# Graph network layer: filtered edge messages scatter-added to nodes, then output projection

A Trainium2 kernel in raw Bass, and a series of changes to it. Each change is traced through the code, then its result is given.

The kernel projects node features into `xw_parts`, then walks the edges in chunks of 512, and a flag selects a hybrid path or a general path. In the hybrid path every engine runs its own software-pipelined `step(u, k)` over the same steps: SP loads rows, PE makes the products, ACT and DVE evacuate and combine them, and the Pool queue scatter-adds the sums to DRAM. Chunks listed in `ON_PE` skip the scatter; their messages are binned on PE in eight jobs through `binned_ps` and `binned`, and dense products then add them into `accT`. The first turns and the last are unrolled with a known `u`, and the turns between run in a `Fori` with a symbolic one. Semaphores written by hand order all of it; most of those in the loop count chunks, jobs or DMA completions.

## The inputs

The reference program's inputs, by name, type and shape:

~~~text
x: float32 [6250, 128]
src: int32 [200000]
dst: int32 [200000]
edge_attr_20: float32 [200000, 20]
edge_weight1: float32 [200000, 1]
L0_gnn_W_in: float32 [128, 128]
L0_gnn_W_f1: float32 [20, 128]
L0_gnn_b_f1: float32 [128]
L0_gnn_W_f2: float32 [128, 128]
L0_gnn_b_f2: float32 [128]
L0_gnn_W_o1: float32 [128, 128]
L0_gnn_b_o1: float32 [128]
L0_gnn_W_o2: float32 [128, 128]
L0_gnn_b_o2: float32 [128]
~~~

## The kernel

This version passes the check below. Parts that the changes do not touch are left out, as marked.

~~~python
from contextlib import ExitStack
import math
import concourse.bass as bass
from concourse import mybir
P = 128
T = 4
CE = P * T
W = 42
KW = 3 * W
U = 12
ON_PE = (5, 11)
BINS = 16
CAP = 64
FIRST_PEELED = 3
def gnn_kernel(nc, x, src, dst, edge_attr, cutoff, W_in, W_f1, b_f1, W_f2, b_f2, W_o1, b_o1, W_o2, b_o2, out):
    fp32, bf16, fp16, i32, i16 = (mybir.dt.float32, mybir.dt.bfloat16, mybir.dt.float16, mybir.dt.int32, mybir.dt.int16)
    ALU, ACT, AX = mybir.AluOpType, mybir.ActivationFunctionType, mybir.AxisListType
    N, F = x.shape
    E, RBF = edge_attr.shape
    NCH = -(-E // CE)
    TAIL = E - CE
    REPEATED = (NCH - 1) * CE - TAIL
    assert REPEATED % T == 0 and REPEATED // T in (0, 32, 48, 64, 96) and F == P
    G = -(-NCH // P)
    rows_of = [min(P, NCH - g * P) for g in range(G)]
    NB = -(-N // P)
    NLAST = N - (NB - 1) * P
    NQ = -(-NB // 4)
    EB = 3
    NPC = -(-NB // EB)
    assert NLAST == P or (NB % 4 == 1 and NB % EB == 1)
    ACC_ROWS = -(-(N + P) // (10 * P)) * 10 * P
    LN2 = math.log(2.0)
    NU = NCH // U
    NPE = NU * len(ON_PE)
    NL = NB * P // BINS
    JT = BINS * CAP // P
    PC = 3 * F + 2
    assert NU >= FIRST_PEELED + 2 and NL <= 512 and NPE % 8 == 0
    acc = [nc.dram_tensor(f"acc{t}", (ACC_ROWS, F), fp32, kind="Internal").ap() for t in range(T)]
    xw_parts = nc.dram_tensor("xw_parts", (3, N, F), fp32, kind="Internal").ap()
    src_rows = nc.dram_tensor("src_rows", (NCH, CE), i16, kind="Internal").ap()
    dst_rows = nc.dram_tensor("dst_rows", (NCH, CE), bf16, kind="Internal").ap()
    ctx = ExitStack()
    with ctx:
        def sb(name, shape, dt=fp32):
            return ctx.enter_context(nc.sbuf_tensor(name, shape, dt))
        def sem(name):
            return ctx.enter_context(nc.semaphore(name))
        def high_half(words):
            return words.bitcast(bf16).rearrange("p (n two) -> p n two", two=2)[:, :, 1]
# ... lines 52 to 62 left out
        KA = T * RBF
# ... lines 64 to 105 left out
        ZB = 10
        assert ACC_ROWS // P % ZB == 0
        NZ = ACC_ROWS // P // ZB
# ... lines 109 to 146 left out
        ps_all = ctx.enter_context(nc.psum_tensor("ps", [P, 8, 512], fp32))
# ... lines 148 to 238 left out
        def quad(q):
            b = range(4 * q, min(4 * q + 4, NB))
            return b, (NLAST if b[-1] == NB - 1 and NLAST < P else P)
        def piece(q):
            return range(EB * q, min(EB * q + EB, NB))
        def stores_until(q_end, h):
            return len(range(h, q_end, 2))
        x_pieces = [range(k * NB // 4, (k + 1) * NB // 4) for k in range(4)]
        quads_stored = [len(range(h, NQ, 2)) for h in range(2)]
        ndma = sum(1 for g in range(G) if min(rows_of[g], NCH - 1 - g * P) > 0) + 1
        def known(c):
            return type(c) is int
        def on_pe(u, k):
            return k % U in ON_PE and (not known(u) or 0 <= u * U + k < NU * U)
        def exists(u, k):
            return not known(u) or 0 <= u * U + k < NCH
        def pool_chunk(u, k):
            return exists(u, k) and not on_pe(u, k)
        def pe_until(u, k):
            if known(u):
                return sum(1 for c in range(min(u * U + k + 1, NU * U)) if c % U in ON_PE)
            q, r = divmod(k, U)
            return (u + q) * len(ON_PE) + sum(1 for n in ON_PE if n <= r)
        def pool_until(u, k):
            if known(u):
                return max(0, min(u * U + k + 1, NCH)) - pe_until(u, k)
            q, r = divmod(k, U)
            return (u + q) * (U - len(ON_PE)) + (r + 1 - sum(1 for n in ON_PE if n <= r))
        def wait(eng, semaphore, value):
            if not known(value) or value > 0:
                eng.wait_ge(semaphore, value)
        def after(eng, semaphore, u, k):
            wait(eng, semaphore, u * U + k + 1)
        def after_slot(eng, semaphores, u, k):
            if not known(u) or u * U + k >= 0:
                wait(eng, semaphores[k % 4], (u * (U // 4) + k // 4 + 1) * 16)
        def src_rows_until(u, k):
            if known(u):
                return sum(1 for c in range(k % 4, u * U + k + 1, 4) if c % U not in ON_PE or c >= NU * U)
            q, r = divmod(k, U)
            ours = [n for n in range(k % 4, U, 4) if n not in ON_PE]
            return (u + q) * len(ours) + sum(1 for n in ours if n <= r)
        BINNED_AT = {4: (0,), 5: (1, 2), 6: (3, 4), 7: (5, 6), 8: (7,)}
        def binnings(u, k):
            jobs = []
            for off in sorted(BINNED_AT, reverse=True):
                if (k - off) % U in ON_PE and on_pe(u, k - off):
                    jobs += [(u, k - off, j) for j in BINNED_AT[off]]
            return jobs
        def dense_job(u, k):
            j = (k - 4) % U
            v = (k - 4 - j) // U - 1
            if j >= JT or known(u) and not 0 <= u + v < NU:
                return None
            return u + v, j
        def hybrid_steps(eng, step):
            for k in (-2, -1):
                step(0, k)
            for u in range(FIRST_PEELED):
                for k in range(U):
                    step(u, k)
            with eng.Fori(0, NU - FIRST_PEELED - 1) as turn:
                for k in range(U):
                    step(turn + FIRST_PEELED, k)
            for c in range((NU - 1) * U, max(NCH + 1, NU * U + 4 + JT)):
                step(c // U, c % U)
        def general_steps(eng, step):
            turns = (NCH - 2 - 6) // 4
            for i in range(-2, 6):
                step(i, i % 4)
            with eng.Fori(0, turns) as turn:
                for j in range(4):
                    step(turn * 4 + (6 + j), (6 + j) % 4)
            for i in range(6 + turns * 4, NCH + 1):
                step(i, i % 4)
        def there(c):
            return not known(c) or 0 <= c < NCH
        def past(eng, semaphore, c, per=1):
            if not known(c) or c >= 0:
                eng.wait_ge(semaphore, c * per + per)
        def past_slot(eng, semaphores, c, slot, dmas=1):
            if not known(c) or c >= 0:
                eng.wait_ge(semaphores[slot], (c - slot) * (4 * dmas) + 16 * dmas)
        def both(eng, value_of, hybrid, general):
            eng.wait_ge(s_flag, 1)
            flag = value_of()
            with eng.If(flag == 1):
                hybrid()
            with eng.Else():
                general()
        block = ctx.enter_context(nc.Block())
        @block.sync
        def _(sp):
            def load_nodes(k):
                b = x_pieces[k]
                whole = b if b[-1] < NB - 1 or NLAST == P else b[:-1]
                sp.dma_start(xs[:, whole[0]:whole[-1] + 1, :],
                             x[whole[0] * P:(whole[-1] + 1) * P, :].rearrange("(b p) f -> p b f", p=P)).then_inc(s_xs[k], 16)
                if len(whole) < len(b):
                    sp.dma_start(xs[0:NLAST, NB - 1, :], x[(NB - 1) * P:N, :]).then_inc(s_xs[k], 16)
# ... lines 339 to 356 left out
            def clear(t, k):
                sp.dma_start(acc[t].rearrange("(k p r) f -> k p (r f)", p=P, r=ZB)[k], zeros).then_inc(s_accz, 16)
# ... lines 359 to 361 left out
            def store_rows(semaphore, a, tile):
                for g in range(G):
                    sp.wait_ge(semaphore, g + 1)
                    sp.dma_start(a[g * P:g * P + rows_of[g], :], tile[0:rows_of[g], g, :]).then_inc(s_rows, 16)
# ... lines 366 to 374 left out
            for q in range(NQ):
# ... lines 376 to 381 left out
                if q == 8:
                    store_rows(s_rel, dst_rows, dst_rel)
            assert early + NQ >= len(clears) and NQ > 8
            sp.wait_ge(s_rows, 16 * 2 * G)
            def after_parts():
                for h in range(2):
                    sp.wait_ge(s_parts[h], 16 * 3 * quads_stored[h])
            def edge_rows(c):
                if known(c) and c == NCH - 1:
                    return edge_attr[TAIL:E, :]
                return edge_attr[bass.ds(c * CE, CE), :]
            def hybrid_loads():
                def step(u, k):
                    n, slot = k + 2, (k + 2) % 4
                    if exists(u, n):
                        c = u * U + n
                        after(sp, s_aTp, u, n - 4)
                        sp.sem_inc(s_sp_go, 1)
                        sp.dma_start(attr[:, slot, :], edge_rows(c).rearrange("(p t) k -> p (t k)", t=T)).then_inc(s_attr[slot], 16)
                        after(sp, s_oh, u, n - 4)
                        sp.sem_inc(s_sp_go, 1)
                        sp.dma_start(dst_b[:, slot, :], dst_rows[bass.ds(c, 1), :].to_broadcast([P, CE])).then_inc(s_dstb[slot], 16)
                    if pool_chunk(u, n):
                        wait(sp, s_first, pool_until(u, n - 4))
                        sp.sem_inc(s_sp_go, 1)
                        sp.dma_start(src_b[:, slot, :], src_rows[bass.ds(u * U + n, 1), :].to_broadcast([P, CE])).then_inc(s_srcb[slot], 16)
                    n, slot = k + 1, (k + 1) % 4
                    if exists(u, n):
                        base = sp.value_load(base_row[0:1, bass.ds(u * U + n, 1)], min_val=0, max_val=N - W)
                        after(sp, s_xgp, u, n - 4)
                        sp.sem_inc(s_sp_go, 1)
                        if known(u) and u * U + n == 0:
                            after_parts()
                        sp.dma_start(xwin[0:KW, slot, :], xw_parts[:, bass.ds(base, W), :]).then_inc(s_xwin[slot], 16)
                hybrid_steps(sp, step)
                for t in range(T):
                    sp.wait_ge(s_scat[t], 16 * pool_until(NU, NCH))
            def general_loads():
                after_parts()
                def step(i, m):
                    c, slot = i + 2, (m + 2) % 4
                    if there(c):
                        past(sp, s_aTp, c - 4)
                        sp.dma_start(attr[:, slot, :], edge_rows(c).rearrange("(p t) k -> p (t k)", t=T)).then_inc(s_attr[slot], 16)
                        past(sp, s_first, c - 4)
                        sp.sem_inc(s_sp_go, 1)
                        sp.dma_start(src_b[:, slot, :], src_rows[bass.ds(c, 1), :].to_broadcast([P, CE])).then_inc(s_srcb[slot], 16)
                        past_slot(sp, s_gath, c - 4, slot, T)
                        sp.sem_inc(s_sp_go, 1)
                        ends = dst[TAIL:E] if known(c) and c == NCH - 1 else dst[bass.ds(c * CE, CE)]
                        sp.dma_start(dst_now[:, slot, :], ends.rearrange("(p t) -> p t", t=T)).then_inc(s_dnow[slot], 16)
                general_steps(sp, step)
                for t in range(T):
                    sp.wait_ge(s_scat[t], 16 * NCH)
            sp.wait_ge(s_base, 1)
            both(sp, lambda: sp.value_load(in_order[0:1, 0:1], min_val=0, max_val=1), hybrid_loads, general_loads)
# ... lines 438 to 445 left out
        def _(pool):
# ... lines 447 to 454 left out
            def to_float(k, g):
                return nc.gpsimd.tensor_copy(chunk_f[0:rows_of[g], k, g, :], chunk_i[0:rows_of[g], k, g, :])
            def to_16_bits(k, g):
                return nc.gpsimd.tensor_copy(src_16[0:rows_of[g], g, :].rearrange("c (t p) -> c p t", t=T),
                                             chunk_i[0:rows_of[g], k, g, :].rearrange("c (p t) -> c p t", t=T))
# ... lines 460 to 468 left out
            def scatter(t, slot):
                pool.sem_inc(s_go, 1)
                nc.gpsimd.indirect_dma_start(
                    out=acc[t], out_offset=bass.IndirectOffsetOnAxis(ap=target[:, slot, t:t + 1], axis=0),
                    in_=summed[:, slot, t * F:(t + 1) * F], in_offset=None,
                    compute_op=ALU.add).then_inc(s_scat[t], 16)
            def hybrid_scatters():
                def step(u, k):
                    n = k - 1
                    if pool_chunk(u, n):
                        wait(pool, s_idx, pool_until(u, n))
                        wait(pool, s_s, pool_until(u, n))
                        for t in range(T):
                            wait(pool, s_scat[t], 16 * (pool_until(u, n) - 1))
                            scatter(t, n % 4)
                hybrid_steps(pool, step)
# ... lines 485 to 487 left out
                def step(i, m):
                    c, slot = i + 1, (m + 1) % 4
                    if there(c):
                        past(pool, s_xg, c - 4)
                        past_slot(pool, s_dnow, c, slot)
                        pool.sem_inc(s_go, 1)
                        for t in range(T):
                            nc.gpsimd.indirect_dma_start(
                                out=gathered[:, slot, t, :], out_offset=None, in_=xw_parts[0],
                                in_offset=bass.IndirectOffsetOnAxis(ap=dst_now[:, slot, t:t + 1], axis=0)).then_inc(s_gath[slot], 16)
                    c, slot = i - 1, (m - 1) % 4
                    if there(c):
                        past(pool, s_idx, c)
                        past(pool, s_s, c)
                        for t in range(T):
                            past(pool, s_scat[t], c - 1, 16)
                            scatter(t, slot)
# ... lines 505 to 522 left out
        def _(act):
# ... lines 524 to 532 left out
            def column(j):
                n, g = divmod(j, G)
                r = rows_of[g]
                act.wait_ge(s_colps, j + 1)
                nc.scalar.activation((src_col, cut_col)[n][:, g * P:g * P + r, :],
                                     ps[4 + j % 2][:, 0:T * r].rearrange("p (t c) -> p c t", t=T), ACT.Copy).then_inc(s_col, 1)
            act.wait_ge(s_var, 1)
            nc.scalar.activation(std[:, :], std[:, :], ACT.Sqrt).then_inc(s_std, 1)
# ... lines 541 to 543 left out
            def relu(q):
                blocks, last = quad(q)
                w = (len(blocks) - 1) * P + last
                act.wait_ge(s_tr, q + 1)
                if q >= 2:
                    act.wait_ge(s_xw, q - 1)
                nc.scalar.activation(hT[:, q % 2, 0:w], ps[q % 2][:, 0:w], ACT.Relu).then_inc(s_hT, 1)
            def whole(q):
                blocks, last = quad(q)
                n = len(blocks)
                r = P if n > 1 else last
                act.wait_ge(s_xw, q + 1)
                if q >= 2:
                    act.wait_ge(s_parts[q % 2], 16 * 3 * (q // 2))
                nc.scalar.activation(parts[0:r, q % 2, 0, 0:n, :], ps[2 + q % 2][0:r, 0:n * F].rearrange("p (b f) -> p b f", f=F),
                                     ACT.Copy).then_inc(s_part[0], 1)
            for q in range(NQ + 1):
                if q < NQ:
                    relu(q)
                if q >= 1:
                    whole(q - 1)
            def softplus(z, a, steps, value):
                nc.scalar.activation(a, z, ACT.Abs).then_inc(steps[0], 1)
                act.wait_ge(steps[0], value)
                nc.scalar.activation(a, a, ACT.Exp, scale=-1.0).then_inc(steps[1], 1)
                act.wait_ge(steps[1], value)
                nc.scalar.activation(a, a, ACT.Ln, bias=1.0).then_inc(steps[2], 1)
            def take_binned(u, n, j):
                kk = pe_until(u, n) - 1
                h = ON_PE.index(n % U)
                q = n // U
                wait(act, s_binps, kk * JT + j + 1)
                wait(act, s_dense, (u + q - 1) * JT + j + 1)
                nc.scalar.activation(binned[:, h, j, :], binned_ps[:, 0:PC], ACT.Copy).then_inc(s_binned, 1)
            def hybrid_evacuations():
                def step(u, k):
                    n = k + 2
                    if exists(u, n):
                        after(act, s_aTp, u, n)
                        after(act, s_hp, u, n - 2)
                        nc.scalar.activation(attrT[0:KA, n % 2, :], attrT_ps[0:KA, n % 2 * P:n % 2 * P + P], ACT.Copy).then_inc(s_aT, 1)
                    jobs = binnings(u, k)
                    n = k + 1
                    if exists(u, n):
                        after(act, s_hp, u, n)
                        after(act, s_h, u, n - 2)
                        softplus(hidden_ps, hidden_exp[:, n % 2, :], (s_size, s_exp, s_log), u * U + n + 1)
                    for job in jobs[:1]:
                        take_binned(*job)
                    n = k
                    if exists(u, n):
                        after(act, s_xgp, u, n)
                        after(act, s_msg, u, n - 2)
                        for t in range(T):
                            last = nc.scalar.activation(xg[:, n % 2, t * F:(t + 1) * F], ps[3][:, t * F:(t + 1) * F], ACT.Copy,
                                                        scale=cut_col[:, bass.ds(u * U + n, 1), t])
                        last.then_inc(s_xg, 1)
                    for job in jobs[1:]:
                        take_binned(*job)
                    n = k - 1
                    if pool_chunk(u, n):
                        wait(act, s_sp, pool_until(u, n))
                        for t in range(T):
                            wait(act, s_scat[t], 16 * pool_until(u, n - 4))
                        nc.scalar.activation(summed[:, n % 4, :], ps[4][:, :], ACT.Copy).then_inc(s_s, 1)
                hybrid_steps(act, step)
            def general_evacuations():
                def step(i, m):
                    c = i + 2
                    if there(c):
                        past(act, s_aTp, c)
                        past(act, s_hp, c - 2)
                        nc.scalar.activation(attrT[0:KA, m % 2, :], attrT_ps[0:KA, m % 2 * P:m % 2 * P + P], ACT.Copy).then_inc(s_aT, 1)
                    c, odd = i + 1, (m + 1) % 2
                    if there(c):
                        past(act, s_hp, c)
                        past(act, s_h, c - 2)
                        softplus(hidden_ps, hidden_exp[:, odd, :], (s_size, s_exp, s_log), c + 1)
                    c, slot, odd = i, m, m % 2
                    if there(c):
                        past_slot(act, s_gath, c, slot, T)
                        past(act, s_msg, c - 2)
                        for t in range(T):
                            last = nc.scalar.activation(xg[:, odd, t * F:(t + 1) * F], gathered[:, slot, t, :], ACT.Copy,
                                                        scale=cut_col[:, bass.ds(c, 1), t])
                        last.then_inc(s_xg, 1)
                    c, slot = i - 1, (m - 1) % 4
                    if there(c):
                        past(act, s_sp, c)
                        for t in range(T):
                            past(act, s_scat[t], c - 4, 16)
                        nc.scalar.activation(summed[:, slot, :], ps[4][:, :], ACT.Copy).then_inc(s_s, 1)
                general_steps(act, step)
            act.wait_ge(s_ones, 1)
# ... lines 638 to 654 left out
        def _(dve):
            chain = [0]
            def link(ins):
                chain[0] += 1
                ins.then_inc(s_chain, 1)
                dve.wait_ge(s_chain, chain[0])
            V = nc.vector
# ... lines 662 to 677 left out
            for k, blocks in enumerate(x_pieces):
                dve.wait_ge(s_xs[k], 32 if k == 3 and NLAST < P else 16)
                for b in blocks:
                    r = P if b < NB - 1 else NLAST
# ... lines 682 to 706 left out
            def normalize(q):
                for b in quad(q)[0]:
                    r = P if b < NB - 1 else NLAST
                    last = V.tensor_scalar(normed[0:r, b, :], xs[0:r, b, :], meanvar[0:r, b, 0:1], rstd[0:r, b:b + 1],
                                           ALU.subtract, ALU.mult)
                last.then_inc(s_norm, 1)
            def less_high(q, k):
                blocks, last = quad(q)
                n = len(blocks)
                r = P if n > 1 else last
                dve.wait_ge(s_part[k], q + 1)
                words = parts[0:r, q % 2, k, 0:n, :].rearrange("p b f -> p (b f)")
                V.tensor_tensor(parts[0:r, q % 2, k + 1, 0:n, :].rearrange("p b f -> p (b f)"), words, high_half(words),
                                ALU.subtract).then_inc(s_part[k + 1], 1)
# ... lines 721 to 746 left out
            def bases():
                dve.wait_ge(s_bps, 1)
                V.tensor_copy(base_row[0:1, 0:NCH], ps[6][0:1, 0:NCH]).then_inc(s_base, 1)
                link(V.tensor_reduce(widest[0:1, 0:1], ps[7][0:1, 0:NCH], AX.X, ALU.max))
            def bins():
# ... lines 752 to 778 left out
            def flag():
                dve.wait_ge(s_rank, 2 * T)
                V.scalar_tensor_tensor(place_col[:, :, :].rearrange("p n t -> p t n"), bin_f[:, :, :].rearrange("p n t -> p t n"), float(CAP),
                                       rank[:, :, :], ALU.mult, ALU.add)
                V.tensor_reduce(rank_max[:, :], rank[:, :, :].rearrange("p t n -> p (t n)"), AX.X, ALU.max).then_inc(s_rmax, 1)
                dve.wait_ge(s_rmps, 1)
                link(V.tensor_reduce(widest[0:1, 1:2], ps[7][0:1, 0:P], AX.X, ALU.max))
# ... lines 786 to 810 left out
            if REPEATED:
                V.memset(cut_col[0:REPEATED // T, NCH - 1, :], 0.0).then_inc(s_cut, 1)
            def duplicates(c, slot, same_half):
                V.tensor_tensor(same_half.rearrange("p (t e) -> p t e", t=T),
                                src_b[:, slot, :].rearrange("p (t e) -> p t e", t=T),
                                src_col[:, bass.ds(c, 1), :].rearrange("p o t -> p (o t)").unsqueeze(2).to_broadcast([P, T, P]),
                                ALU.is_equal).then_inc(s_same, 1)
                for t in range(T):
                    last = V.scalar_tensor_tensor(same_earlier[:, t * P:(t + 1) * P], src_b[:, slot, t * P:(t + 1) * P],
                                                  src_col[:, bass.ds(c, 1), t], earlier[:, :],
                                                  ALU.is_equal, ALU.mult, accum_out=n_earlier[:, slot, t:t + 1])
                last.then_inc(s_first, 1)
            def move(slot):
                V.tensor_scalar(moved[:, slot, :], n_earlier[:, slot, :], 0.0, spare_row[:, 0:1], ALU.is_gt, ALU.mult).then_inc(s_moved, 1)
            def aim(c, slot):
                V.tensor_tensor(target[:, slot, :], moved[:, slot, :], src_col[:, bass.ds(c, 1), :].rearrange("p o t -> p (o t)"),
                                ALU.max).then_inc(s_idx, 1)
            def combine(odd):
                V.scalar_tensor_tensor(hidden[:, odd, :], hidden_ps, 0.0, hidden_exp[:, odd, :], ALU.max, ALU.add).then_inc(s_h, 1)
            def hybrid_work():
                def places(u, n, tiles):
                    kk = pe_until(u, n) - 1
                    h = ON_PE.index(n % U)
                    if tiles[0] == 0:
                        wait(dve, s_binps, (kk - 1) * JT)
                    for t in tiles:
                        V.tensor_scalar(place[:, h, t, :], counting[:, :], place_col[:, bass.ds(kk, 1), t], None,
                                        ALU.is_equal).then_inc(s_place, 1)
                def step(u, k):
                    n = k + 1
                    if exists(u, n):
                        after_slot(dve, s_dstb, u, n)
                        after(dve, s_xgp, u, n - 2)
                        V.tensor_scalar(onehot[0:KW, n % 2, :], dst_b[0:KW, n % 4, :], row_in_window[0:KW, 0:1], None,
                                        ALU.is_equal).then_inc(s_oh, 1)
                        after(dve, s_log, u, n)
                        after(dve, s_fp, u, n - 1 - 1)
                        combine(n % 2)
                    n = k
                    if pool_chunk(u, n):
                        wait(dve, s_srcb[n % 4], 16 * src_rows_until(u, n))
                        wait(dve, s_sp, pool_until(u, n - 2))
                        duplicates(u * U + n, n % 4, same[:, n % 2, :])
                    if exists(u, n):
                        after(dve, s_fp, u, n)
                        after(dve, s_xg, u, n)
                        if on_pe(u, n):
                            kk = pe_until(u, n) - 1
                            wait(dve, s_binps, (kk - 1) * JT)
                            V.tensor_tensor(payload[:, ON_PE.index(n % U), :, 0:F], ps[2].rearrange("p (t f) -> p t f", t=T),
                                            xg[:, n % 2, :].rearrange("p (t f) -> p t f", t=T), ALU.mult).then_inc(s_msg, 1)
                            places(u, n, (0, 1))
                        else:
                            V.tensor_tensor(message[:, n % 2, :], ps[2], xg[:, n % 2, :], ALU.mult).then_inc(s_msg, 1)
                    if pool_chunk(u, n):
                        wait(dve, s_first, pool_until(u, n))
                        move(n % 4)
                        wait(dve, s_moved, pool_until(u, n))
                        for t in range(T):
                            wait(dve, s_scat[t], 16 * pool_until(u, n - 4))
                        aim(u * U + n, n % 4)
                    n = k - 1
                    if on_pe(u, n):
# ... lines 874 to 876 left out
                        def top(i):
                            return payload_high[:, h, :, i * F:(i + 1) * F]
                        after(dve, s_msg, u, n)
                        V.tensor_copy(payload[:, h, :, 3 * F:PC], digits[:, bass.ds(kk, 1), :, :].rearrange("p o t d -> p (o t) d"))
                        V.tensor_tensor(middle, whole, top(0), ALU.subtract).then_inc(s_mid, 1)
                        wait(dve, s_mid, kk + 1)
                        V.tensor_tensor(low, middle, top(1), ALU.subtract).then_inc(s_pay, 1)
                    if on_pe(u, k - 2):
                        places(u, k - 2, (2,))
# ... lines 886 to 888 left out
                    if job:
                        v, j = job
                        wait(dve, s_dense, v * JT + j + 1)
                        into = accT[:, 2 * j:2 * j + 2, :]
                        if known(v) and v == 0:
# ... lines 894 to 897 left out
                    if job:
                        v, j = job
                        wait(dve, s_dense, v * JT + j - 1)
                        for r in range(len(ON_PE)):
                            wait(dve, s_binned, (v * len(ON_PE) + r) * JT + j + 1)
                            V.tensor_scalar(in_node[:, j % 2, r, :], counting[:, 0:NL], binned[:, r, j, 3 * F:3 * F + 1],
                                            binned[:, r, j, 3 * F + 1:PC], ALU.subtract, ALU.is_equal).then_inc(s_node, 1)
                hybrid_steps(dve, step)
                dve.wait_ge(s_accT, NU * JT)
            def general_work():
                V.memset(accT, 0.0).then_inc(s_accz_T, 1)
                dve.wait_ge(s_accz_T, 1)
                def step(i, m):
                    c, odd = i + 1, (m + 1) % 2
                    if there(c):
                        past(dve, s_log, c)
                        past(dve, s_fp, c - 2)
                        combine(odd)
                    c, slot, odd = i, m, m % 2
                    if there(c):
                        past_slot(dve, s_srcb, c, slot)
                        past(dve, s_sp, c - 2)
                        duplicates(c, slot, same[:, odd, :])
                        past(dve, s_fp, c)
                        past(dve, s_xg, c)
                        V.tensor_tensor(message[:, odd, :], ps[2], xg[:, odd, :], ALU.mult).then_inc(s_msg, 1)
                        past(dve, s_first, c)
                        move(slot)
                        past(dve, s_moved, c)
                        for t in range(T):
                            past(dve, s_scat[t], c - 4, 16)
                        aim(c, slot)
# ... lines 930 to 955 left out
            def out_hidden(q):
                n, h = len(piece(q)) * P, q % 2
                dve.wait_ge(s_lo1, q + 1)
                if q >= 2:
                    dve.wait_ge(s_o2, q - 1)
                V.scalar_tensor_tensor(hid_o[:, h, 0:n], ps[4 + h][:, 0:n], bo1_negative[:, 0:1], log_o[:, h, 0:n], ALU.max, ALU.add).then_inc(s_o1s, 1)
            def finish(q):
                b, h = piece(q), q % 2
                r = NLAST if b[-1] == NB - 1 else P
                dve.wait_ge(s_o2, q + 1)
                if q >= 2:
                    dve.wait_ge(s_ost[h], 16 * stores_until(q - 1, h))
                V.tensor_tensor(out_sb[0:r, h, 0:len(b), :], ps[6 + h][0:r, 0:len(b) * F].rearrange("p (b f) -> p b f", f=F),
                                xs[0:r, b[0]:b[-1] + 1, :], ALU.add).then_inc(s_o, 1)
# ... lines 970 to 979 left out
        def _(pe):
            MM, TR = nc.tensor.matmul, nc.tensor.transpose
            pe.wait_ge(s_const, 1)
            def tr(q):
# ... lines 984 to 987 left out
                for j, b in enumerate(blocks):
                    r = last if j == len(blocks) - 1 else P
                    ins = TR(ps[q % 2][:, j * P:j * P + r], normed[0:r, b, :], ident[0:r, 0:r])
                ins.then_inc(s_tr, 1)
            def product(q):
                blocks, last = quad(q)
# ... lines 994 to 996 left out
                for j, b in enumerate(blocks):
                    r = last if j == len(blocks) - 1 else P
                    ins = MM(ps[2 + q % 2][0:r, j * F:(j + 1) * F], hT[:, q % 2, j * P:j * P + r], w_in[:, :], start=True, stop=True)
                ins.then_inc(s_xw, 1)
            def column(j):
                n, g = divmod(j, G)
# ... lines 1003 to 1009 left out
                for t in range(T):
                    ins = TR(ps[4 + j % 2][:, t * r:(t + 1) * r],
                             chunk_f[0:r, k, g, :].rearrange("c (p t) -> c t p", t=T)[:, t, :], ident[0:r, 0:r])
                ins.then_inc(s_colps, 1)
            def bases():
                pe.wait_ge(s_diag, 1)
                pe.wait_ge(s_biasr, 1)
                for k in range(2):
                    for g in range(G):
                        r = rows_of[g]
                        ins = MM(ps[6 + k][:, g * P:g * P + r], ones[0:r, :], diag[0:r, g, k, 0:r], start=True, stop=True)
                ins.then_inc(s_bps, 1)
            def ranks(j):
                t, h = divmod(j, 2)
                n = NPE // 4
                pe.wait_ge(s_inbin, t + 1)
                if j == 0:
                    pe.wait_ge(s_col, 2 * G)
                wait(pe, s_rank, j)
                for s in range(2):
                    first = h * (NPE // 2) + s * n
                    for b in range(t + 1):
                        ins = MM(ps[4 + s][:, 0:n * BINS], ones_bf[:, :] if b < t else later_bf[:, :],
                                 in_bin[:, b, first:first + n, :].rearrange("p n b -> p (n b)"), start=(b == 0), stop=(b == t))
                ins.then_inc(s_rkps, 1)
            pe.wait_ge(s_w, 16 * (7 + 2 * T))
            pe.wait_ge(s_shift, 1)
            MM(ps[6][:, 0:F], ones[:, :], w_f2[:, :], start=True, stop=True)
            MM(ps[6][:, F:2 * F], bo1_less_ln2[:, :], w_o2[:, :], start=True, stop=True).then_inc(s_bias, 1)
            for j in range(2 * G):
                column(j)
# ... lines 1041 to 1051 left out
            def transposed_attr(slot, odd):
                TR(attrT_ps[0:KA, odd * P:odd * P + P], attr[:, slot, :], ident[:, :]).then_inc(s_aTp, 1)
            def hidden_product(odd):
                for t in range(T):
                    ins = MM(hidden_ps[:, t * P:(t + 1) * P], w_f1[:, t, :], attrT[0:KA + 1, odd, :], start=True, stop=True)
                ins.then_inc(s_hp, 1)
            def filter_product(odd):
                MM(ps[2], ones_bf[:, :], bf2_parts[:, :, :].rearrange("p t f -> p (t f)"), start=True, stop=False, skip_group_check=True)
                for t in range(T):
                    ins = MM(ps[2][:, t * F:(t + 1) * F], hidden[:, odd, t * P:(t + 1) * P], w_f2[:, :],
                             start=False, stop=(t == T - 1), skip_group_check=True)
                ins.then_inc(s_fp, 1)
            def same_product(odd):
                for t in range(T):
                    ins = MM(ps[4][:, t * F:(t + 1) * F], same[:, odd, t * P:(t + 1) * P], message[:, odd, t * F:(t + 1) * F],
                             start=True, stop=True)
                ins.then_inc(s_sp, 1)
            payload_high = payload.rearrange("p h t c -> p (h t c)").bitcast(bf16).rearrange(
                "p (h t c two) -> p h t c two", h=2, t=T, two=2)[:, :, :, :, 1]
            def bin_up(u, n, j):
                kk = pe_until(u, n) - 1
                h = ON_PE.index(n % U)
                if j == 0:
                    wait(pe, s_pay, kk + 1)
                    wait(pe, s_place, T * (kk + 1))
                wait(pe, s_binned, kk * JT + j)
                for t in range(T):
                    ins = MM(binned_ps[:, 0:PC], place[:, h, t, j * P:(j + 1) * P], payload_high[:, h, t, :],
                             start=(t == 0), stop=(t == T - 1))
                ins.then_inc(s_binps, 1)
            def hybrid_products():
                def step(u, k):
                    n = k + 2
                    if exists(u, n):
                        after_slot(pe, s_attr, u, n)
                        after(pe, s_aT, u, n - 1)
                        transposed_attr(n % 4, n % 2)
                    n = k + 1
                    if exists(u, n):
                        after(pe, s_aT, u, n)
                        after(pe, s_h, u, n - 1)
                        hidden_product(n % 2)
                    job = dense_job(u, k)
                    if job:
                        v, j = job
                        wait(pe, s_node, (v * JT + j + 1) * len(ON_PE))
                        wait(pe, s_accT, v * JT + j)
                        for h in range(len(ON_PE)):
                            for i in range(3):
                                for r in range(2):
                                    rows = slice(r * CAP, (r + 1) * CAP)
                                    ins = MM(ps[6 + r][:, 0:NL], binned[rows, h, j, i * F:(i + 1) * F], in_node[rows, j % 2, h, :],
                                             start=(h == 0 and i == 0), stop=(h == len(ON_PE) - 1 and i == 2))
                        ins.then_inc(s_dense, 1)
                    jobs = binnings(u, k)
                    for job in jobs[:1]:
                        bin_up(*job)
                    n = k
                    if exists(u, n):
                        after(pe, s_oh, u, n)
                        after_slot(pe, s_xwin, u, n)
                        after(pe, s_xg, u, n - 1)
                        for t in range(T):
                            ins = MM(ps[3][:, t * F:(t + 1) * F], onehot[0:KW, n % 2, t * P:(t + 1) * P],
                                     high_half(xwin[0:KW, n % 4, :]), start=True, stop=True)
                        ins.then_inc(s_xgp, 1)
                        after(pe, s_h, u, n)
                        after(pe, s_msg, u, n - 1)
                        filter_product(n % 2)
                    for job in jobs[1:]:
                        bin_up(*job)
                    n = k - 1
                    if pool_chunk(u, n):
                        wait(pe, s_same, pool_until(u, n))
                        after(pe, s_msg, u, n)
                        wait(pe, s_s, pool_until(u, n) - 1)
                        same_product(n % 2)
                hybrid_steps(pe, step)
            def general_products():
                def step(i, m):
                    c, slot, odd = i + 2, (m + 2) % 4, m % 2
                    if there(c):
                        past_slot(pe, s_attr, c, slot)
                        past(pe, s_aT, c - 1)
                        transposed_attr(slot, odd)
                    c, odd = i + 1, (m + 1) % 2
                    if there(c):
                        past(pe, s_aT, c)
                        past(pe, s_h, c - 1)
                        hidden_product(odd)
                    c, odd = i, m % 2
                    if there(c):
                        past(pe, s_h, c)
                        past(pe, s_msg, c - 1)
                        filter_product(odd)
                    c, odd = i - 1, (m - 1) % 2
                    if there(c):
                        past(pe, s_same, c)
                        past(pe, s_msg, c)
                        past(pe, s_s, c - 1)
                        same_product(odd)
                general_steps(pe, step)
            both(pe, lambda: pe.value_load(in_order[0:1, 0:1], min_val=0, max_val=1), hybrid_products, general_products)
            for q in range(NPC + 2):
                if q < NPC:
# ... lines 1157 to 1160 left out
                    for j in range(n):
                        ins = TR(ps[2 + h][:, j * P:(j + 1) * P], total[:, h, j * F:(j + 1) * F], ident[:, :])
                    ins.then_inc(s_tp, 1)
                if 1 <= q < NPC + 1:
                    k, h = q - 1, (q - 1) % 2
                    n = len(piece(k)) * P
                    pe.wait_ge(s_t, k + 1)
                    if k >= 2:
                        pe.wait_ge(s_o1s, k - 1)
                    MM(ps[4 + h][:, 0:n], w_o1[:, :], totalT[:, h, 0:n], start=True, stop=True).then_inc(s_o1, 1)
                if q >= 2:
                    k, h = q - 2, q % 2
# ... lines 1173 to 1175 left out
                    for j in range(len(piece(k))):
                        ins = MM(ps[6 + h][:, j * F:(j + 1) * F], hid_o[:, h, j * P:(j + 1) * P], w_o2[:, :], start=True, stop=True)
                    ins.then_inc(s_o2, 1)
_INS = ['x', 'src', 'dst', 'edge_attr_20', 'edge_weight1', 'L0_gnn_W_in', 'L0_gnn_W_f1', 'L0_gnn_b_f1', 'L0_gnn_W_f2',
        'L0_gnn_b_f2', 'L0_gnn_W_o1', 'L0_gnn_b_o1', 'L0_gnn_W_o2', 'L0_gnn_b_o2']
def kernel(**inputs):
# ... lines 1182 to 1187 left out
    for name in _INS:
        a = _np.ascontiguousarray(inputs[name])
        arrays[f"in_{name}_dram"] = a
        args.append(nc.dram_tensor(f"in_{name}_dram", a.shape, _mybir.dt.from_np(a.dtype), kind="ExternalInput").ap())
    shape = arrays["in_x_dram"].shape
    args.append(nc.dram_tensor("out_dram", shape, _mybir.dt.float32, kind="ExternalOutput").ap())
# ... lines 1194 to 1197 left out
~~~

## The check

Each version is built for the chip and then run in the instruction-level simulator with its race detector on. The run must end, and the outputs must be finite and agree with the reference within bounds. A version can fail by a data race (a PSUM bank conflict among them), a semaphore race, a deadlock, NaN or inf, wrong values, a read of memory that it has not written, or a refusal by the build. The simulator fills memory that was never written with NaN and refuses most reads of bytes that still belong to an earlier tile.

## Change 1, to the kernel above

~~~diff
--- before.py
+++ after.py
@@ -7,11 +7,11 @@
 CE = P * T
 W = 42
 KW = 3 * W
-U = 12
-ON_PE = (5, 11)
+U = 8
+ON_PE = (3, 7)
 BINS = 16
 CAP = 64
-FIRST_PEELED = 3
+FIRST_PEELED = 2
 def gnn_kernel(nc, x, src, dst, edge_attr, cutoff, W_in, W_f1, b_f1, W_f2, b_f2, W_o1, b_o1, W_o2, b_o2, out):
     fp32, bf16, fp16, i32, i16 = (mybir.dt.float32, mybir.dt.bfloat16, mybir.dt.float16, mybir.dt.int32, mybir.dt.int16)
     ALU, ACT, AX = mybir.AluOpType, mybir.ActivationFunctionType, mybir.AxisListType
~~~

The change shortens the hybrid loop's turn from 12 chunks to 8, puts chunks 3 and 7 of each turn on the PE path, and peels two turns instead of three. Two things are to be checked: whether `bin_up` and `take_binned` keep one order where jobs of two chunks meet in a step, and whether every slice of `accT` gets its first write from a step whose turn `v` is known as 0.

With `U = 8` and `ON_PE = (3, 7)` the PE chunks are four apart, so at `k` 3 and 7 `binnings` finds two of them: offset 8 gives job 7 of the older chunk, offset 4 job 0 of the newer. `sorted(BINNED_AT, reverse=True)` lists the older first. PE and ACT both take `jobs[:1]` ahead of the `ps[3]` product or its copy and `jobs[1:]` behind it, so `kk * JT + j` rises by one per job on both engines. The order holds.

`dense_job` now has `j = (k - 4) % 8`. Turn 0's jobs 0 to 3 fall at `k` 4 to 7 of turn 1, its jobs 4 to 7 at `k` 0 to 3 of turn 2. With `FIRST_PEELED = 2` turn 2 is the first pass of the `Fori`. There `u` is `turn + FIRST_PEELED`, so `known(v)` is false and `if known(v) and v == 0:` is never taken for these jobs.

The only printed clearing, `V.memset(accT, 0.0)`, stands in `general_work`. DVE therefore accumulates into `accT[:, 8:16, :]`, parts of which nothing has written, and reads them uninitialized.

Verdict: it reads memory that it has not written, or goes out of bounds.

Result: the version read memory that it had not written, or went out of bounds.

~~~text
RuntimeError: Attempt to read data for sbuf tensor region1 (id: 36) accessed memory that's partially uninitialized
~~~

## Change 2, to the kernel above

~~~diff
--- before.py
+++ after.py
@@ -7,8 +7,8 @@
 CE = P * T
 W = 42
 KW = 3 * W
-U = 12
-ON_PE = (5, 11)
+U = 8
+ON_PE = (3, 7)
 BINS = 16
 CAP = 64
 FIRST_PEELED = 3
@@ -275,9 +275,7 @@
         def src_rows_until(u, k):
             if known(u):
                 return sum(1 for c in range(k % 4, u * U + k + 1, 4) if c % U not in ON_PE or c >= NU * U)
-            q, r = divmod(k, U)
-            ours = [n for n in range(k % 4, U, 4) if n not in ON_PE]
-            return (u + q) * len(ours) + sum(1 for n in ours if n <= r)
+            return u * (U // 4) + k // 4 + 1
         BINNED_AT = {4: (0,), 5: (1, 2), 6: (3, 4), 7: (5, 6), 8: (7,)}
         def binnings(u, k):
             jobs = []
@@ -286,9 +284,9 @@
                     jobs += [(u, k - off, j) for j in BINNED_AT[off]]
             return jobs
         def dense_job(u, k):
-            j = (k - 4) % U
+            j = (k - 4) % JT
             v = (k - 4 - j) // U - 1
-            if j >= JT or known(u) and not 0 <= u + v < NU:
+            if known(u) and not 0 <= u + v < NU:
                 return None
             return u + v, j
         def hybrid_steps(eng, step):
@@ -300,7 +298,7 @@
             with eng.Fori(0, NU - FIRST_PEELED - 1) as turn:
                 for k in range(U):
                     step(turn + FIRST_PEELED, k)
-            for c in range((NU - 1) * U, max(NCH + 1, NU * U + 4 + JT)):
+            for c in range((NU - 1) * U, (NU + 1) * U + 4 + JT):
                 step(c // U, c % U)
         def general_steps(eng, step):
             turns = (NCH - 2 - 6) // 4
@@ -1103,9 +1101,17 @@
                                     ins = MM(ps[6 + r][:, 0:NL], binned[rows, h, j, i * F:(i + 1) * F], in_node[rows, j % 2, h, :],
                                              start=(h == 0 and i == 0), stop=(h == len(ON_PE) - 1 and i == 2))
                         ins.then_inc(s_dense, 1)
-                    jobs = binnings(u, k)
-                    for job in jobs[:1]:
-                        bin_up(*job)
+                    for v, n, j in binnings(u, k):
+                        kk = pe_until(v, n) - 1
+                        h = ON_PE.index(n % U)
+                        if j == 0:
+                            wait(pe, s_pay, kk + 1)
+                            wait(pe, s_place, T * (kk + 1))
+                        wait(pe, s_binned, kk * JT + j)
+                        for t in range(T):
+                            ins = MM(binned_ps[:, 0:PC], place[:, h, t, j * P:(j + 1) * P], payload_high[:, h, t, :],
+                                     start=(t == 0), stop=(t == T - 1))
+                        ins.then_inc(s_binps, 1)
                     n = k
                     if exists(u, n):
                         after(pe, s_oh, u, n)
@@ -1118,8 +1124,6 @@
                         after(pe, s_h, u, n)
                         after(pe, s_msg, u, n - 1)
                         filter_product(n % 2)
-                    for job in jobs[1:]:
-                        bin_up(*job)
                     n = k - 1
                     if pool_chunk(u, n):
                         wait(pe, s_same, pool_until(u, n))
~~~

The change sets turns of 8 chunks, simplifies `src_rows_until` and `dense_job`, lengthens the closing steps, and runs all PE binning jobs before `xwin`'s product. Two things are to be checked: whether each binning job's waits, `s_binned` included, can be met without PE work issued later, and whether `dense_job` and the closing steps yield each dense job exactly once.

A step holds up to two binning jobs, and PE's second waits for `s_binned` of the first. ACT copies `jobs[:1]` ahead of `after(act, s_xgp, u, n)`. Up to there it needs `s_aTp` and `s_hp`, raised earlier in PE's step, `s_h` from an earlier DVE step, and `s_dense` from dense jobs that PE issued ahead of the binning. The second copy follows the `xg` copies; on PE the first wait for it is in the next step, behind this step's `s_xgp`. Job 0 runs four steps after its chunk, `s_pay` is raised one step after it, and at 12 chunks per turn job 0, as `jobs[:1]`, already stood before the `xwin` product with the same `s_place` wait.

With g = 8 * u + k, `dense_job` yields job number g - 12. Jobs 0 to 8 * NU - 1 thus fall one each on steps 12 to 8 * NU + 11. The closing steps run to 8 * NU + 19; later ones have a turn of `NU` or more and return None. Turn 0's jobs lie in steps 12 to 19, inside the 24 peeled ones, so `v` is known as 0 when `accT` is first written.

Verdict: it passes the check.

Result: the version passed the check.

## Change 3, on top of change 2

~~~diff
--- before.py
+++ after.py
@@ -11,7 +11,7 @@
 ON_PE = (3, 7)
 BINS = 16
 CAP = 64
-FIRST_PEELED = 3
+FIRST_PEELED = 2
 def gnn_kernel(nc, x, src, dst, edge_attr, cutoff, W_in, W_f1, b_f1, W_f2, b_f2, W_o1, b_o1, W_o2, b_o2, out):
     fp32, bf16, fp16, i32, i16 = (mybir.dt.float32, mybir.dt.bfloat16, mybir.dt.float16, mybir.dt.int32, mybir.dt.int16)
     ALU, ACT, AX = mybir.AluOpType, mybir.ActivationFunctionType, mybir.AxisListType
@@ -272,10 +272,6 @@
         def after_slot(eng, semaphores, u, k):
             if not known(u) or u * U + k >= 0:
                 wait(eng, semaphores[k % 4], (u * (U // 4) + k // 4 + 1) * 16)
-        def src_rows_until(u, k):
-            if known(u):
-                return sum(1 for c in range(k % 4, u * U + k + 1, 4) if c % U not in ON_PE or c >= NU * U)
-            return u * (U // 4) + k // 4 + 1
         BINNED_AT = {4: (0,), 5: (1, 2), 6: (3, 4), 7: (5, 6), 8: (7,)}
         def binnings(u, k):
             jobs = []
@@ -394,10 +390,8 @@
                     if exists(u, n):
                         c = u * U + n
                         after(sp, s_aTp, u, n - 4)
-                        sp.sem_inc(s_sp_go, 1)
                         sp.dma_start(attr[:, slot, :], edge_rows(c).rearrange("(p t) k -> p (t k)", t=T)).then_inc(s_attr[slot], 16)
                         after(sp, s_oh, u, n - 4)
-                        sp.sem_inc(s_sp_go, 1)
                         sp.dma_start(dst_b[:, slot, :], dst_rows[bass.ds(c, 1), :].to_broadcast([P, CE])).then_inc(s_dstb[slot], 16)
                     if pool_chunk(u, n):
                         wait(sp, s_first, pool_until(u, n - 4))
@@ -407,7 +401,6 @@
                     if exists(u, n):
                         base = sp.value_load(base_row[0:1, bass.ds(u * U + n, 1)], min_val=0, max_val=N - W)
                         after(sp, s_xgp, u, n - 4)
-                        sp.sem_inc(s_sp_go, 1)
                         if known(u) and u * U + n == 0:
                             after_parts()
                         sp.dma_start(xwin[0:KW, slot, :], xw_parts[:, bass.ds(base, W), :]).then_inc(s_xwin[slot], 16)
@@ -566,13 +559,6 @@
                 nc.scalar.activation(a, a, ACT.Exp, scale=-1.0).then_inc(steps[1], 1)
                 act.wait_ge(steps[1], value)
                 nc.scalar.activation(a, a, ACT.Ln, bias=1.0).then_inc(steps[2], 1)
-            def take_binned(u, n, j):
-                kk = pe_until(u, n) - 1
-                h = ON_PE.index(n % U)
-                q = n // U
-                wait(act, s_binps, kk * JT + j + 1)
-                wait(act, s_dense, (u + q - 1) * JT + j + 1)
-                nc.scalar.activation(binned[:, h, j, :], binned_ps[:, 0:PC], ACT.Copy).then_inc(s_binned, 1)
             def hybrid_evacuations():
                 def step(u, k):
                     n = k + 2
@@ -586,8 +572,6 @@
                         after(act, s_hp, u, n)
                         after(act, s_h, u, n - 2)
                         softplus(hidden_ps, hidden_exp[:, n % 2, :], (s_size, s_exp, s_log), u * U + n + 1)
-                    for job in jobs[:1]:
-                        take_binned(*job)
                     n = k
                     if exists(u, n):
                         after(act, s_xgp, u, n)
@@ -596,8 +580,13 @@
                             last = nc.scalar.activation(xg[:, n % 2, t * F:(t + 1) * F], ps[3][:, t * F:(t + 1) * F], ACT.Copy,
                                                         scale=cut_col[:, bass.ds(u * U + n, 1), t])
                         last.then_inc(s_xg, 1)
-                    for job in jobs[1:]:
-                        take_binned(*job)
+                    for v, n, j in jobs:
+                        kk = pe_until(v, n) - 1
+                        h = ON_PE.index(n % U)
+                        wait(act, s_binps, kk * JT + j + 1)
+                        wait(act, s_dense, (pe_until(v, n - U) + len(ON_PE) - 1) // len(ON_PE) * JT - JT + j + 1 if known(v)
+                             else (v + n // U) * JT - JT + j + 1)
+                        nc.scalar.activation(binned[:, h, j, :], binned_ps[:, 0:PC], ACT.Copy).then_inc(s_binned, 1)
                     n = k - 1
                     if pool_chunk(u, n):
                         wait(act, s_sp, pool_until(u, n))
@@ -846,7 +835,8 @@
                         combine(n % 2)
                     n = k
                     if pool_chunk(u, n):
-                        wait(dve, s_srcb[n % 4], 16 * src_rows_until(u, n))
+                        if not known(u) or u * U + n >= 0:
+                            wait(dve, s_srcb[n % 4], 16 * ((u * U + n - n % 4) // 4 + 1) if known(u) else 16 * (u * (U // 4) + n // 4 + 1))
                         wait(dve, s_sp, pool_until(u, n - 2))
                         duplicates(u * U + n, n % 4, same[:, n % 2, :])
                     if exists(u, n):
@@ -1066,17 +1056,6 @@
                 ins.then_inc(s_sp, 1)
             payload_high = payload.rearrange("p h t c -> p (h t c)").bitcast(bf16).rearrange(
                 "p (h t c two) -> p h t c two", h=2, t=T, two=2)[:, :, :, :, 1]
-            def bin_up(u, n, j):
-                kk = pe_until(u, n) - 1
-                h = ON_PE.index(n % U)
-                if j == 0:
-                    wait(pe, s_pay, kk + 1)
-                    wait(pe, s_place, T * (kk + 1))
-                wait(pe, s_binned, kk * JT + j)
-                for t in range(T):
-                    ins = MM(binned_ps[:, 0:PC], place[:, h, t, j * P:(j + 1) * P], payload_high[:, h, t, :],
-                             start=(t == 0), stop=(t == T - 1))
-                ins.then_inc(s_binps, 1)
             def hybrid_products():
                 def step(u, k):
                     n = k + 2
~~~

The change peels two turns, drops three `s_sp_go` increments, rewrites DVE's `s_srcb` wait, and inlines ACT's binned copies, all after the `xg` copies. Two things are to be checked: whether every slice of `accT` is first written by a step with `v` known as 0, and whether ACT can raise `s_binned` for a step's first job before PE's second job waits on it, given `s_xgp`.

`dense_job` places turn 0's jobs 4 to 7 at `k` 0 to 3 of turn 2. Two peeled turns make turn 2 the first `Fori` pass, where `known(v)` is false, so those slices of `accT` get no first write with `v` known as 0. That is a fault, but it lies at step 16 and beyond.

In step 7 ACT copies job 0 of chunk 3, and `s_binned` becomes 1. Step 8 has jobs 1 and 2 of that chunk. In the version it starts from, PE already runs both before the `ps[3]` product. Job 1 needs `s_binned` 1 and goes; job 2 needs 2. ACT's copy of job 1 now follows the `xg` copies, behind a wait for `s_xgp` 9. PE raises that ninth count only after job 2. PE waits for ACT's copy, and ACT waits for PE's product.

This stops at step 8, ahead of the `accT` fault. The new `s_srcb` wait is wrong too, as it counts slot 3's PE chunks, which are never loaded, but only a tail chunk in slot 3 would meet it.

Verdict: it deadlocks.

Result: the version deadlocked.

~~~text
DeadlockException: Deadlock detected!
simulate(): machine quiescent with 13 timeline(s) still parked — deadlock:
  Core 0: PE waits for ACT, ACT waits for PE.
  The program has branches, so an instruction said to be still to come may never run.
  Core 0: PE is stuck at I-7915 (Matmult, kernel.py:1091): binned_ready (Sem197) is 1 and must be >= 2. ACT I-3155 (Activation, kernel.py:589) would add 1, but comes 5 instructions after I-3149, where ACT is stuck; 62 more instructions would add to it.
  Core 0: ACT is stuck at I-3149 (EventSemaphore, just before kernel.py:580): xg_in_psum (Sem187) is 8 and must be >= 9. PE I-7925 (Matmult, kernel.py:1100) would add 1, but comes 8 instructions after I-7915, where PE is stuck; 30 more instructions would add to it.
[cut]
~~~
